# A change to a kernel

A Trainium2 kernel in raw Bass. Each change is traced through the code before it is run; then its result is given, and at the end why.

## The kernel

This version passes the check below. Parts that the changes do not touch are left out, as marked.

~~~python
from contextlib import ExitStack
import concourse.bass as bass
from concourse import mybir
F32 = mybir.dt.float32
U8 = mybir.dt.uint8
I32 = mybir.dt.int32
U32 = mybir.dt.uint32
ALU = mybir.AluOpType
ACT = mybir.ActivationFunctionType
AX_X = mybir.AxisListType.X
P = 128
D = 128
KT = 4
BLOCK = P * KT
# ... lines 15 to 19 left out
TW = 132
T0W = 136
ONE, AS, AD, MAP = 128, 129, 130, 132
XB, NA, GB = 0, D, T0W
# ... lines 24 to 29 left out
RING = 16
# ... lines 31 to 33 left out
        self.eng, self.sem, self.base, self.per, self.k = eng, sem, i * per, per, 0
# ... lines 35 to 48 left out
        self.n, self.i, self.m, self.s2, self.s4, self.t4 = n, i, m, m % 2, m % 4, i + m // 4
class Pass:
# ... lines 51 to 58 left out
    def sb(self, name, shape, dt=F32):
        return self.ctx.enter_context(self.nc.sbuf_tensor(f"{self.name}_{name}", shape, dt))
    def ps(self, name, banks=1):
        return self.ctx.enter_context(self.nc.psum_tensor(f"{self.name}_{name}", [P, 512] if banks == 1 else [P, banks, 512], F32))
    def sem(self, name):
        self.owned.append(self.nc.alloc_semaphore(f"{self.name}_{name}"))
        return self.owned[-1]
    def sems(self, name, n):
        return [self.sem(f"{name}{k}") for k in range(n)]
# ... lines 68 to 76 left out
def done(eng, sem, b, back=0):
    if not isinstance(b.n, int) or b.n >= back:
        eng.wait_ge(sem, b.n + (1 - back))
def landed(eng, sems, b, back=0, each=16):
    if not isinstance(b.n, int) or b.n >= back:
        eng.wait_ge(sems[b.s4], (b.t4 + (1 if back == 0 else 0)) * each)
# ... lines 83 to 87 left out
def times(eng, steps, n, loop=True):
    steps = [(s[0], s[1], s[2] if len(s) > 2 else n) for s in steps]
    lo = max(max(lag for _, lag, _ in steps) + 4, PEEL)
    hi = min(lag + k for _, lag, k in steps if lag + k > lo)
    rounds = max((hi - lo) // 4, 0) if loop else 0
    def at_time(t, i=None, m=0):
        for step, lag, k in steps:
            if i is not None:
                if lag + k > lo:
                    step(Block(t - lag, i, m - lag))
            elif 0 <= t - lag < k:
                step(Block(t - lag, 0, t - lag))
    for t in range(lo):
        at_time(t)
    if rounds:
        with eng.Fori(0, rounds) as i:
            for u in range(4):
                at_time(i * 4 + (lo + u), i, lo + u)
    for t in range(lo + rounds * 4, max(lag + k for _, lag, k in steps)):
        at_time(t)
class Weights:
    def __init__(self, kn, q):
        self.kn = kn
# ... lines 111 to 119 left out
        kn, a, ld = self.kn, self.kn.a, self.ld
# ... lines 121 to 143 left out
    def vector(self, v, pa, pc):
        kn, W, Wt, brow, ln, mean, beta_mean, bfan = self.kn, self.W, self.Wt, self.brow, self.ln, self.mean, self.beta_mean, self.bfan
# ... lines 146 to 173 left out
        v.tensor_tensor(cg[:, 1:4, :], cg[:, 1:4, :], pc[:, 0:3 * TW].rearrange("p (l w) -> p l w", w=TW), ALU.add)
class PlainConstants:
    N_LD = 15 + 1 + 3 + 2
    def __init__(self, kn, q):
        self.kn = kn
# ... lines 179 to 182 left out
        self.ld, self.ch, self.vr, self.sr, self.tr, self.st_ = (q.sem(f"plain_{n}") for n in (
            "loaded", "steps", "variance_ready", "deviation_ready", "rows_ready", "stored"))
    def load(self, sp):
        kn, a, ld = self.kn, self.kn.a, self.ld
# ... lines 187 to 199 left out
        kn = self.kn
# ... lines 201 to 208 left out
        kn, br, lw, bb, B, nbb, tc, b2, m, bn, mv, rs = (self.kn, self.br, self.lw, self.bb, self.B, self.nbb, self.tc, self.b2, self.m, self.bn,
                                                         self.mv, self.rs)
# ... lines 211 to 250 left out
class Kernel:
    def __init__(self, nc, a, out, N, E):
        self.nc, self.a, self.out = nc, a, out
        self.C = C = -(-E // BLOCK) * KT
        self.G = C // KT
        self.NBLK = -(-N // BLOCK)
        self.NP = self.NBLK * BLOCK
        self.K = K = C
        self.KG = self.G
        self.HALF = K // 2
        self.ND = K * P
        assert self.HALF <= P and K % 2 == 0 and self.NBLK % 2 == 0 and self.NP // P % (2 * C // KT) == 0
    def dram(self, name, shape, dt=F32):
        return self.nc.dram_tensor(name, shape, dt, kind="Internal").ap()
    def dense_at(self, ap, n, f0=0, f1=None):
        v = ap[0:self.NP, f0:f1 if f1 else ap.shape[1]]
        return v.rearrange("(b p k) d -> b p k d", p=P, k=KT)[bass.ds(n, 1)].rearrange("b p k d -> (b p) k d")
    def z_at(self, n):
        return self.zd[bass.ds(n, 1)].rearrange("b p n -> (b p) n")
    def slot_at(self, ap, base, n, f0=0, f1=None):
        v = ap[base:base + self.ND, f0:f1 if f1 else ap.shape[1]]
        return v.rearrange("(b p k) d -> b p k d", p=P, k=KT)[bass.ds(n, 1)].rearrange("b p k d -> (b p) k d")
    def build(self):
        nc, C, K, NP, ND, HALF, KG = self.nc, self.C, self.K, self.NP, self.ND, self.HALF, self.KG
        self.rec_s = self.dram("records", (1 + ND + 1, REC))
        self.rec_d = self.rec_s[1:1 + ND]
        self.same_d = self.dram("same_as_before", (ND,), U8)
# ... lines 278 to 283 stand in the diff
        self.rt = [None] + [self.dram(f"rel_rows{l}", (ND + P, D)) for l in (1, 2)]
        self.ry = [self.dram(f"rel_y{l}", (ND, D)) for l in (0, 1)]
        self.st = [self.dram(f"sage_rows{l}", (NP + ND, D)) for l in range(3)]
        self.hTs = [self.dram(f"sage_slots_t{l}", (KG, P, BLOCK)) for l in range(3)]
        self.zd = self.dram("plain_z_t", (self.NBLK, P, BLOCK))
        self.based = self.dram("base_slots", (ND, D))
        self.f = self.dram("features", (NP + ND, D))
        with ExitStack() as ctx:
# ... lines 292 to 299 left out
            self.dst_i = keep("dst_i", [P, K], U32)
            self.src2_i = keep("src2_i", [P, K], U32)
            self.put_i = keep("put_i", [P, K], U32)
# ... lines 303 to 306 left out
            with ExitStack() as gat:
# ... lines 308 to 314 left out
                self.row01 = gat.enter_context(nc.sbuf_tensor("row01", [1, 2, K], F32))
                self.Wg = gat.enter_context(nc.sbuf_tensor("Wg", [P, 4, TW], F32))
                self.cg = gat.enter_context(nc.sbuf_tensor("cg", [P, 4, TW], F32))
                self.Gc = gat.enter_context(nc.sbuf_tensor("Gc", [P, D], F32))
                self.g3 = gat.enter_context(nc.sbuf_tensor("g3", [P, D], F32))
# ... lines 320 to 326 stand in the diff
                    self.order()
                    self.graph()
                    self.dense0()
                self.H = gat.enter_context(nc.sbuf_tensor("H", [P, K, T0W], F32))
                self.lt = gat.enter_context(nc.sbuf_tensor("logit_terms", [P, 2, K], F32))
# ... lines 332 to 362 left out
    def run_in(self, q, *streams):
        block = q.block()
        @block.sync
        def _(sp):
            times(sp, in_turn(s.sync(sp) for s in streams), self.KG)
# ... lines 368 to 374 left out
        def _(pe):
            times(pe, in_turn(s.tensor(pe) for s in streams), self.KG)
            for s in streams:
                s.last_tensor(pe)
        @block.scalar
        def _(act):
            times(act, in_turn(s.scalar(act) for s in reversed(streams)), self.KG)
        @block.vector
        def _(v):
# ... lines 384 to 392 stand in the diff
        NJ = NP // P
        with Pass(self.nc, "rec") as q:
            rec = q.sb("rec", [P, C, REC])
            raw = q.sb("raw", [P, 3, C], I32)
# ... lines 397 to 409 left out
            wld, ld, eld = q.sem("weights_in"), q.sem("loaded"), q.sems("edges_in", 4)
            idr, wt, wtk, vm, vk = (q.sem(n) for n in ("ident_ready", "we_turned", "we_kept", "vte_made", "vte_kept"))
            tr, tk, dm, dk = (q.sem(n) for n in ("edges_turned", "edges_kept", "dots_made", "dots_kept"))
            snz, snr, mpz, mpr, recz, recr, st_ = (q.sem(n) for n in ("ends_zeroed", "ends_ready", "map_zeroed", "map_ready", "rec_zeroed", "rec_ready", "stored"))
# ... lines 414 to 417 left out
            def _(sp):
# ... lines 419 to 424 left out
                def load(b):
                    done(sp, tr, b, 4)
                    sp.dma_start(ea[:, b.s4, :, :], e_v[bass.ds(b.n, 1)].rearrange("g p k d -> (g p) k d")).then_inc(eld[b.s4], 16)
                def store(b):
                    sp.wait_ge(recr, 1)
                    done(sp, dk, b)
                    rows = self.rec_d.rearrange("(g k p) w -> g p k w", k=KT, p=P)[bass.ds(b.n, 1)].rearrange("g p k w -> (g p) k w")
                    sp.dma_start(rows, rec[:, bass.ds(b.n * KT, KT), :]).then_inc(st_, 16)
# ... lines 433 to 435 left out
                times(sp, [(load, 0), (store, 4)], G)
                self.weights.load(sp)
                self.plain_constants.load(sp)
                sp.wait_ge(st_, 16 * (G + 2))
            @block.scalar
            def _(act):
                act.wait_ge(snr, 2)
                for j, r in enumerate((0, 1 + ND)):
                    act.dma_start(rec_s[r:r + 1], sent[0:1, j, :]).then_inc(st_, 16)
                act.wait_ge(wt, 1)
                act.activation(weT[:, :, :].rearrange("p l d -> p (l d)"), psw[:, :], ACT.Copy).then_inc(wtk, 1)
                def keep_edges(b):
# ... lines 448 to 457 stand in the diff
                pool.wait_ge(idr, 1)
                pool.affine_select(out=ident[:, :], in_=ident[:, :], compare_op=ALU.not_equal, fill=1.0,
                                   base=0, pattern=[[-1, P]], channel_multiplier=1).then_inc(idr, 1)
                pool.wait_ge(mpz, 1)
                pool.iota(self_map[:, :, 0], [[1, NJ]], base=0, channel_multiplier=NJ, allow_small_or_imprecise_dtypes=True).then_inc(mpr, 1)
                pool.wait_ge(mpz, 2)
                for k in range(KT):
                    pool.iota(self.mapv[:, :, k, 0], [[BLOCK, self.KG]], base=NP + k, channel_multiplier=KT, allow_small_or_imprecise_dtypes=True)
            @block.tensor
            def _(pe):
# ... lines 468 to 489 left out
                times(pe, [(turn, 0), (dots, 1)], G)
# ... lines 491 to 493 left out
            def _(v):
# ... lines 495 to 515 left out
                def keep_dots(b):
                    done(v, dm, b)
                    v.tensor_copy(rec[:, bass.ds(b.n * KT, KT), R_TE:R_TE + 4],
                                  psd[b.s2][:, :].rearrange("p (k n) -> p k n", k=KT)[:, :, 0:4]).then_inc(dk, 1)
                times(v, [(keep_dots, 0)], G)
                v.memset(self.mapv[:, :, :, :], 0.0).then_inc(mpz, 1)
# ... lines 522 to 529 left out
    def order(self):
        a, C, G, ident, rec_d = self.a, self.C, self.G, self.ident, self.rec_d
        moved = self.dram("records_moved", (C * P, REC))
        with Pass(self.nc, "order") as q:
# ... lines 534 to 536 left out
            rank_i = q.sb("rank_i", [P, C], U32)
            local = q.sb("local", [P, BLOCK])
            row_i = q.sb("row_i", [P, BLOCK], I32)
            row = q.sb("row", [P, BLOCK])
            before = q.sb("before", [P, BLOCK])
# ... lines 542 to 544 left out
            ix = q.sb("ix", [P, 1], U32)
            io, fl = q.sem("numbers_ready"), q.sem("ranks_ready")
            row_in, row_used, ch, ixr, rec_in, put, gate, mvd, num, vgate = (q.sem(n) for n in ("row_in", "row_used", "steps", "index_ready", "record_in",
                                                                                   "record_put", "gate", "records_moved", "numbers_less", "vector_gate"))
            block = q.block()
            @block.sync
            def _(sp):
                unordered = sp.value_load(self.flag[0:1, 0:1], min_val=0, max_val=1)
                with sp.If(unordered > 0):
                    with sp.Fori(0, G) as g:
                        sp.wait_ge(row_used, g + 1)
                        sp.dma_start(row_i[:, :], a["dst_rows"][bass.ds(g * BLOCK, BLOCK)].partition_broadcast(P)).then_inc(row_in, 16)
                    def bring(c):
                        sp.wait_ge(put, c * 16)
                        sp.dma_start(rec[:, :], rec_d[bass.ds(c * P, P), :]).then_inc(rec_in, 16)
# ... lines 560 to 566 left out
            def _(pool):
                pool.iota(number[:, :], [[P, C]], base=0, channel_multiplier=1, allow_small_or_imprecise_dtypes=True).then_inc(io, 1)
                pool.iota(local[:, :], [[1, BLOCK]], base=0, channel_multiplier=0, allow_small_or_imprecise_dtypes=True).then_inc(io, 1)
                bound = pool.to_reg(C * P - 1)
                unordered = pool.value_load(self.flag[0:1, 0:1], min_val=0, max_val=1)
                with pool.If(unordered > 0):
                    with pool.Fori(0, C) as c:
                        pool.wait_ge(ixr, c + 1)
                        pool.sem_inc(gate, 1)
                        pool.wait_ge(rec_in, c * 16 + 16)
                        pool.sem_inc(gate, 1)
                        pool.indirect_dma_start(moved, bass.IndirectOffsetOnAxis(ix[:, 0:1], 0), rec[:, :], None,
                                                bounds_check=bound, oob_is_err=False).then_inc(put, 16)
            @block.vector
            def _(v):
# ... lines 582 to 588 left out
                with v.If(unordered > 0):
                    v.sem_inc(row_used, 1)
                    with v.Fori(0, G) as g:
                        v.wait_ge(row_in, g * 16 + 16)
                        v.tensor_copy(row[:, :], row_i[:, :]).then_inc(row_used, 1)
                        v.wait_ge(row_used, g + 2)
                        v.sem_inc(vgate, 1)
                        with v.Fori(0, C) as c:
                            st = Chain(v, ch, g * C + c, 5)
                            st.base = st.base + 10
                            d_, n_, r_ = own[:, bass.ds(c, 1)], number[:, bass.ds(c, 1)], rank[:, bass.ds(c, 1)]
                            st.run(v.tensor_scalar(before[:, :], local[:, :], n_, None, ALU.is_lt))
                            st.mark(v.scalar_tensor_tensor(hit[:, 0, :], row[:, :], d_, before[:, :], ALU.is_equal, ALU.mult))
                            st.run(v.tensor_scalar(hit[:, 1, :], row[:, :], d_, None, ALU.is_lt))
                            st.run(v.tensor_reduce(got[:, :], hit[:, :, :].rearrange("p a n -> p (a n)"), AX_X, ALU.add))
                            st.run(v.tensor_tensor(r_, r_, got[:, :], ALU.add))
                        v.tensor_scalar(number[:, :], number[:, :], float(-BLOCK), None, ALU.add).then_inc(num, 1)
# ... lines 606 to 608 left out
                    def index(c):
                        v.wait_ge(put, c * 16)
                        v.tensor_copy(ix[:, :], rank_i[:, bass.ds(c, 1)]).then_inc(ixr, 1)
# ... lines 612 to 614 left out
    def graph(self):
        K, KG, HALF, ND, ident, rec_s = self.K, self.KG, self.HALF, self.ND, self.ident, self.rec_s
        RW = P + 2
        with Pass(self.nc, "graph") as q:
            rl = q.sb("rl", [HALF, 2, RW, REC])
            d = q.sb("d", [HALF, 2, RW])
            before = q.sb("before", [HALF, 2, P], U8)
# ... lines 622 to 637 left out
            pf = [q.ps(f"f{k}") for k in range(3)]
# ... lines 639 to 641 left out
            er, et, cr, ct, ohr, mr = (q.sem(n) for n in ("ends_ready", "ends_turned", "carries_ready", "carries_turned", "kinds_ready", "map_rows_ready"))
            block = q.block()
            by_row = lambda ap: ap.rearrange("(g r p) -> r g p", g=2, p=P)
            pt, pa, pc_ = pr[:, 0, :], pr[:, 1, :], pr[:, 2, :]
# ... lines 646 to 658 stand in the diff
                    rows = bass.AP(rec_s.tensor, rec_s.offset + g * HALF * P * REC, [[P * REC, HALF], [1, RW * REC]])
                    sp.dma_start(rl[:, g, :, :].rearrange("r m w -> r (m w)"), rows).then_inc(ld, 16)
                sp.wait_ge(sbr, 1)
                sp.dma_start(by_row(self.same_d), before[:, :, :]).then_inc(sbst, 16)
# ... lines 663 to 672 left out
            def _(pe):
                self.weights.tensor(pe, pt, pa, pc_)
                pe.wait_ge(fr, 1)
                def flip(src_of, bank, half):
                    for g in range(2):
                        o = half * K + g * HALF
                        mm = pe.transpose(pf[bank][:, o:o + HALF], src_of(g), ident[0:HALF, 0:HALF])
# ... lines 680 to 718 left out
            def _(v):
# ... lines 720 to 732 left out
                st.run(v.tensor_scalar(put[:, :, :], re[:, :, :], float(SKIP), None, ALU.mult))
# ... lines 734 to 749 left out
                st.run(last)
                st.run(v.drain())
                st.run(v.tensor_copy(ends[:, 0:5, :], F[:, :, :, P - 1]))
                v.sem_inc(er, 1)
# ... lines 754 to 761 stand in the diff
                v.memset(crow[:, :, 0:1], 0.0)
                for b in range(3):
                    v.tensor_copy(rowv[:, 2 * b:2 * b + 2, :].rearrange("o f c -> o (f c)"), pr[0:1, b, 0:2 * K])
                st.run(v.tensor_copy(rowv[:, 6, :], pr[0:1, 3, 0:K]))
# ... lines 766 to 774 left out
                v.tensor_copy(terms[:, 0, 0:2, :].rearrange("p l c -> p (l c)"), pf[0][:, 0:2 * K])
                st.run(v.tensor_copy(terms[:, 0, 2:4, :].rearrange("p l c -> p (l c)"), pf[1][:, 0:2 * K]))
# ... lines 777 to 799 left out
                for n in range(8):
                    last = v.scalar_tensor_tensor(kind[:, n, :, :], mine[:, :, :, R_TYPE], float(n), fill[:, 1], ALU.is_equal, ALU.mult)
                last.then_inc(ohr, 1)
                v.wait_ge(ft, 3)
                v.tensor_copy(terms[:, 1, 0:2, :].rearrange("p l c -> p (l c)"), pf[0][:, 0:2 * K])
                st.run(v.tensor_copy(terms[:, 1, 2:4, :].rearrange("p l c -> p (l c)"), pf[1][:, 0:2 * K]))
                v.sem_inc(tmr, 1)
# ... lines 807 to 819 stand in the diff
        FULL = GB + TW
        with Pass(self.nc, "x") as q:
# ... lines 822 to 833 stand in the diff
                def load(b):
                    done(sp, xm, b, 4)
# ... lines 836 to 843 stand in the diff
            @block.gpsimd
            def _(pool):
                self.place_in_map(pool, self.EARLY, K)
                for j in range(RING):
                    pool.wait_ge(self.placed[j], len(range(j, K, RING)) * 16)
            @block.tensor
            def _(pe):
# ... lines 851 to 856 left out
                def product(b):
                    done(pe, tk, b)
                    done(pe, om, b, 2)
                    for k in range(KT):
                        mm = pe.matmul(pM[b.s2][:, k // 2, (k % 2) * TW:(k % 2 + 1) * TW], xT[:, b.s2, k * P:(k + 1) * P], self.Wg[:, 0, :], start=True, stop=True)
                    mm.then_inc(mm_, 1)
                times(pe, [(turn, 0), (product, 1)], NBLK)
            @block.scalar
            def _(act):
                def keep(b):
                    done(act, tr, b)
                    done(act, mm_, b, 2)
                    act.activation(xT[:, b.s2, :], pT[b.s2][:, :], ACT.Copy).then_inc(tk, 1)
# ... lines 870 to 875 stand in the diff
                    landed(v, stored, b, 4)
                    for h in range(2):
                        last = v.tensor_tensor(row[:, b.s4, 2 * h:2 * h + 2, GB:FULL], pM[b.s2][:, h, 0:2 * TW].rearrange("p (k w) -> p k w", k=2),
                                               spread(self.cg[:, 0, :], 2), ALU.add)
                    last.then_inc(om, 1)
                def centre(b):
                    done(v, om, b)
                    v.tensor_copy(row[:, b.s4, :, NA:GB], fan(na[:, bass.ds(b.n * KT, KT)], GB - NA))
                    for k in range(KT):
                        last = v.scalar_tensor_tensor(row[:, b.s4, k, XB:XB + D], x[:, b.s4, k, :], row[:, b.s4, k, GB + MEAN:GB + MEAN + 1], self.b3[:, :], ALU.add, ALU.add)
                    last.then_inc(xm, 1)
                times(v, [(centre, 2), (out, 1)], NBLK)
    def end_norm(self, q):
        e = {n: q.sb(n, s) for n, s in (("xx", [P, 4, KT, D]), ("v", [P, 4, KT, D]), ("bn", [P, 2, KT, 6]), ("mv", [P, 4, KT, 2]),
                                        ("sd2", [P, 2, KT]), ("r2", [P, 4, KT]), ("nb", [P, 4, KT]))}
        xin = q.sems("x_in", 4)
        gr, va, bs, ag, s2, rr2, gate, nb, nm = (q.sem(n) for n in ("gamma_done", "x_added", "stats_made", "aggregated", "deviation2_ready",
                                                                 "scale2_ready", "gate", "shift_ready", "normed"))
        return e, xin, gr, va, bs, ag, s2, rr2, gate, nb, nm
    def end_steps(self, parts, y_of, rr, y_ready, r_ready, x_at, stored, gamma_row):
        e, xin, gr, va, bs, ag, s2, rr2, gate, nb, nm = parts
# ... lines 897 to 901 left out
        def gamma(v):
            def step(b):
# ... lines 904 to 907 left out
                else:
                    landed(v, stored, b, 4)
# ... lines 910 to 926 left out
        def aggregate(v):
            def step(b):
                done(v, bs, b)
                done(v, nm, b, 4)
                v.sem_inc(gate, 1)
# ... lines 932 to 952 left out
        def norm(act):
            o = e.get("o", e["v"])
            def step(b):
                done(act, nb, b)
                if o is not e["v"] and stored:
                    landed(act, stored, b, 4)
# ... lines 959 to 963 left out
    def soft(self, l):
        K, HALF, ident, H = self.K, self.HALF, self.ident, self.H
        with Pass(self.nc, f"soft{l}") as q:
# ... lines 967 to 986 left out
            def _(v):
# ... lines 988 to 994 left out
                if l == 0:
                    v.tensor_copy(self.idx[:, :], H[:, 0:K, MAP])
# ... lines 997 to 1042 left out
    def slots(self, l):
        K, KG, NP, ND, ident, H, HALF = self.K, self.KG, self.NP, self.ND, self.ident, self.H, self.HALF
        end = l == 3
        with Pass(self.nc, f"d{l}") as q:
# ... lines 1047 to 1054 left out
            hin, stored = q.sems("rows_in", 4), q.sems("stored", 4)
            ow, um, tr, scn, sq, ssm, vr, sdm, rrd = (q.sem(n) for n in ("own_weighed", "weighed", "turned", "summed", "squares_made", "squares_summed",
                                                                        "variance_ready", "deviation_ready", "scale_ready"))
            if end:
# ... lines 1059 to 1061 left out
                xin = q.sems("x_in", 4)
# ... lines 1063 to 1078 left out
            def _(sp):
# ... lines 1080 to 1082 left out
                def store(b):
                    if end:
                        done(sp, nm, b)
                        sp.dma_start(self.slot_at(self.n0, NP, b.n), n0[:, b.s4]).then_inc(stored[b.s4], 16)
                    else:
                        done(sp, om, b)
                        sp.dma_start(self.slot_at(self.tab[l + 1], NP, b.n), res[:, b.s4]).then_inc(stored[b.s4], 16)
# ... lines 1090 to 1093 left out
                for j in range(4):
                    sp.wait_ge(stored[j], len(range(j, KG, 4)) * 16)
# ... lines 1096 to 1144 left out
            def _(act):
# ... lines 1146 to 1166 left out
                def heads(b):
                    done(act, om, b)
                    act.activation(self.asad[:, bass.ds(b.n * KT, KT), :], res[:, b.s4, :, AS:AD + 1], ACT.Copy).then_inc(ac, 1)
# ... lines 1170 to 1182 left out
            def _(v):
# ... lines 1184 to 1224 left out
                def variance(b):
                    done(v, ssm, b)
                    done(v, sdm, b, 4)
                    v.tensor_tensor(ve[:, b.s4, :], pS[:, 0:KT], self.te2[:, bass.ds(b.n * KT, KT)], ALU.add).then_inc(vr, 1)
# ... lines 1229 to 1259 left out
        self.sb = keep("sage_b", [P, 3])
        self.Wl = keep("Wl", [P, 2 * D])
        self.nak = keep("nak", [P, self.NBLK * KT])
    def constants(self, relation):
        a, K, NP, ND, nc, keep = self.a, self.K, self.NP, self.ND, self.nc, self.keep
# ... lines 1265 to 1344 left out
def all_landed(eng, sems, n):
    r = len(sems)
    for j in range(r):
        eng.wait_ge(sems[j], len(range(j, n, r)) * 16)
# ... lines 1349 to 1351 left out
class RelSlots(Stream):
    def __init__(self, kn, q, l):
        self.kn, self.l, self.last = kn, l, l == 2
        self.G = q.sb("G", [P, 4, KT, D])
# ... lines 1356 to 1366 left out
        self.gin, self.ohin, self.pin = (q.sems(n, 4) for n in ("rows_in", "kinds_in", "before_in"))
        if l < 2:
            self.stored, self.ystored = q.sems("stored", 4), q.sems("y_stored", 4)
# ... lines 1370 to 1372 left out
        if self.last:
# ... lines 1374 to 1381 left out
            self.tstored, self.rstored = q.sems("turned_stored", 4), q.sems("rows_stored", 4)
            self.gate, self.xb, self.ntr, self.ntk, self.rm, self.rk = (
                q.sem(n) for n in ("store_gate", "x_beta", "out_turned", "out_kept", "rows_made", "rows_kept"))
# ... lines 1385 to 1387 left out
    def sync(self, sp):
        kn, l = self.kn, self.l
        def load(b):
            done(sp, self.mtm, b, self.Y)
            sp.dma_start(self.oh[:, b.m % self.Y, :], kn.oh_d[:, bass.ds(b.n * BLOCK, BLOCK)]).then_inc(self.ohin[b.s4], 16)
# ... lines 1393 to 1395 left out
        def load_x(b):
            done(sp, self.parts[3], b, 4)
            sp.dma_start(self.parts[0]["xx"][:, b.s4], kn.slot_at(kn.n0, kn.NP, b.n)).then_inc(self.parts[1][b.s4], 16)
# ... lines 1399 to 1401 left out
        def store(b):
            done(sp, self.um, b)
            sp.dma_start(kn.slot_at(kn.rt[l + 1], 0, b.n), self.u[:, b.s4]).then_inc(self.stored[b.s4], 16)
        def store_nT(b):
            done(sp, self.ntk, b)
            sp.sem_inc(self.gate, 1)
            sp.dma_start(kn.hTs[0][bass.ds(b.n, 1)].rearrange("b p n -> (b p) n"), self.nT[:, b.s2, :]).then_inc(self.tstored[b.s4], 16)
        def store_rows(b):
            done(sp, self.rk, b)
            sp.dma_start(kn.slot_at(kn.st[0], kn.NP, b.n), self.res[:, b.s2]).then_inc(self.rstored[b.s4], 16)
# ... lines 1412 to 1416 left out
    def gpsimd(self, pool):
        kn, l = self.kn, self.l
        table, index, n = (kn.n0, kn.idx, kn.NP + kn.ND) if l == 0 else (kn.rt[l], kn.idx2, kn.ND + P)
        bound = pool.to_reg(n - 1)
        for g in range(kn.KG):
            if g >= 4:
                pool.wait_ge(self.mtm, g - 3)
            for k in range(KT):
                c = g * KT + k
                pool.indirect_dma_start(self.G[:, g % 4, k, :], None, table, bass.IndirectOffsetOnAxis(index[:, c:c + 1], 0),
                                        bounds_check=bound, oob_is_err=False).then_inc(self.gin[g % 4], 16)
    def tensor(self, pe):
        kn, l = self.kn, self.l
# ... lines 1430 to 1461 left out
        kn, l = self.kn, self.l
# ... lines 1463 to 1495 left out
        kn, l = self.kn, self.l
# ... lines 1497 to 1544 left out
class SageSlots(Stream):
    def __init__(self, kn, q, l):
        self.kn, self.l, self.last = kn, l, l == 2
        self.G = q.sb("G", [P, 4, KT, D])
# ... lines 1549 to 1556 left out
        self.gin, self.hin, self.stored, self.tstored = (q.sems(n, 4) for n in ("rows_in", "own_in", "stored", "turned_stored"))
        (self.tr, self.scn, self.shd, self.ownm, self.zm, self.tk, self.rm, self.rk) = (
            q.sem(n) for n in ("turned", "summed", "shares_ready", "own_made", "mixed", "result_kept", "rows_made", "rows_kept"))
        if self.last:
# ... lines 1561 to 1566 left out
            self.nin = q.sems("n1_in", 4)
            self.bstored = q.sems("base_stored", 4)
# ... lines 1569 to 1572 left out
    def sync(self, sp):
        kn, l = self.kn, self.l
        def load(b):
            done(sp, self.ownm, b, 4)
            sp.dma_start(self.hT[:, b.s4, :], kn.hTs[l][bass.ds(b.n, 1)].rearrange("b p n -> (b p) n")).then_inc(self.hin[b.s4], 16)
        def load_n1(b):
            done(sp, self.zm, b, 4)
            sp.dma_start(self.n1[:, b.s4, :], kn.hTs[0][bass.ds(b.n, 1)].rearrange("b p n -> (b p) n")).then_inc(self.nin[b.s4], 16)
        def store_turned(b):
            done(sp, self.tk, b)
            sp.dma_start(kn.hTs[l + 1][bass.ds(b.n, 1)].rearrange("b p n -> (b p) n"), self.zT[:, b.m % self.R, :]).then_inc(self.tstored[b.s4], 16)
        def store(b):
            done(sp, self.rk, b)
            sp.dma_start(kn.slot_at(kn.f if self.last else kn.st[l + 1], kn.NP, b.n), self.res[:, b.s4]).then_inc(self.stored[b.s4], 16)
# ... lines 1587 to 1593 left out
    def gpsimd(self, pool):
        kn = self.kn
        bound = pool.to_reg(kn.NP + kn.ND - 1)
        for g in range(kn.KG):
            if g >= 4:
                pool.wait_ge(self.tr, g - 3)
            for k in range(KT):
                c = g * KT + k
                pool.indirect_dma_start(self.G[:, g % 4, k, :], None, kn.st[self.l], bass.IndirectOffsetOnAxis(kn.idx[:, c:c + 1], 0),
                                        bounds_check=bound, oob_is_err=False).then_inc(self.gin[g % 4], 16)
    def tensor(self, pe):
        kn, l = self.kn, self.l
# ... lines 1606 to 1645 left out
        kn, l = self.kn, self.l
# ... lines 1647 to 1684 left out
    def vector(self, v):
        kn, l = self.kn, self.l
# ... lines 1687 to 1704 left out
        def attr(b):
# ... lines 1706 to 1708 left out
            v.tensor_tensor(self.na[:, b.s4, :], self.rr[:, b.s4, :], kn.nakD[:, bass.ds(b.n * KT, KT)], ALU.mult).then_inc(self.nar, 1)
# ... lines 1710 to 1720 left out
class PathSlots(Stream):
    def __init__(self, kn, q):
        self.kn = kn
        self.G = kn.shares
# ... lines 1725 to 1741 left out
        self.gin, self.stored = q.sems("rows_in", 4), q.sems("placed", 4)
        self.zeroed, self.cst, self.lin, self.bin_ = q.sem("weights_zeroed"), q.sem("constants"), q.sem("records_in"), q.sems("base_in", 4)
# ... lines 1744 to 1749 left out
    def sync(self, sp):
        kn = self.kn
        for j in range(2):
            part = slice(j * kn.K // 4, (j + 1) * kn.K // 4)
            sp.dma_start(self.recs[:, part, :], kn.rec_d.rearrange("(c e) w -> e c w", e=P)[:, part, R_SH:R_SH + PATH]).then_inc(self.lin, 16)
# ... lines 1755 to 1762 left out
    def gpsimd(self, pool):
        kn = self.kn
        bound = pool.to_reg(kn.NP + kn.ND - 1)
        bound_o = pool.to_reg(kn.NP - 1)
        LATE = 12
        def place(g):
            pool.wait_ge(self.om, g + 1)
            for k in range(KT):
                c = g * KT + k
                pool.indirect_dma_start(kn.out, bass.IndirectOffsetOnAxis(kn.put_i[:, c:c + 1], 0), self.v[:, g % 4, k, :], None,
                                        bounds_check=bound_o, oob_is_err=False).then_inc(self.stored[g % 4], 16)
        for g in range(kn.KG):
            if g >= 2:
                pool.wait_ge(self.gin[(g - 2) % 4], ((g - 2) // 4 + 1) * 16 * KT)
            for k in range(KT):
                c = g * KT + k
                pool.indirect_dma_start(self.G[:, c, :], None, kn.f, bass.IndirectOffsetOnAxis(kn.idx[:, c:c + 1], 0),
                                        bounds_check=bound, oob_is_err=False).then_inc(self.gin[g % 4], 16)
# ... lines 1781 to 1784 left out
        for j in range(4):
            pool.wait_ge(self.stored[j], len(range(j, kn.KG, 4)) * 16 * KT)
    def tensor(self, pe):
        kn = self.kn
# ... lines 1789 to 1821 left out
    def scalar(self, act):
        kn = self.kn
        for j in range(2, 4):
            part = slice(j * kn.K // 4, (j + 1) * kn.K // 4)
            act.dma_start(self.recs[:, part, :], kn.rec_d.rearrange("(c e) w -> e c w", e=P)[:, part, R_SH:R_SH + PATH]).then_inc(self.lin, 16)
# ... lines 1827 to 1854 left out
    def vector(self, v):
        kn = self.kn
# ... lines 1857 to 1860 left out
        def pick(b):
            done(v, self.lr, b, 4)
            done(v, self.mm, b, 4)
            v.tensor_copy(self.rec[:, b.s4, :, 0:PATH], self.recs[:, bass.ds(b.n * KT, KT), :]).then_inc(self.rp, 1)
        def products(b):
# ... lines 1866 to 1869 left out
            v.tensor_tensor(self.t3[:, :, :].rearrange("p k (u m) -> p k u m", m=3), self.G[:, bass.ds(b.n * KT, KT), MUL:].rearrange("p k (u m) -> p k u m", m=3), sh, ALU.mult).then_inc(self.a1, 1)
        def scalars(b):
            done(v, self.mm, b, 1)
            v.tensor_tensor(self.g0[:, :, :], self.G[:, bass.ds(b.n * KT, KT), 0:MUL], self.w[:, b.s2, :, MUL:2 * MUL], ALU.mult).then_inc(self.a2, 1)
# ... lines 1874 to 1877 left out
        def messages(b):
            done(v, self.tr, b, 2)
            v.tensor_tensor(self.msg[:, b.s2, :, 0, :], self.G[:, bass.ds(b.n * KT, KT), :], self.U[:, b.s2], ALU.mult)
# ... lines 1881 to 1892 left out
        def alpha(b):
            done(v, self.wm, b)
            done(v, self.vm, b, 2)
            v.tensor_tensor(self.al[:, b.s2, :].rearrange("p (h k) -> p h k", h=2), self.pw[:, :, D:2 * (D + 1):D + 1],
                            kn.kk[:, bass.ds(b.n * KT, KT)].rearrange("p (h k) -> p h k", h=2), ALU.mult).then_inc(self.alm, 1)
        def mix(b):
# ... lines 1899 to 1901 left out
            landed(v, self.stored, b, 4, 16 * KT)
# ... lines 1903 to 1914 left out
    def __init__(self, kn, q, l, banks=None):
        self.kn, self.l = kn, l
        HALF, K = kn.HALF, kn.K
# ... lines 1918 to 1928 left out
        kn, HALF, ident, pA, pB = self.kn, self.kn.HALF, self.kn.ident, self.pA, self.pB
# ... lines 1930 to 1947 left out
        kn, K, HALF, pA, pB = self.kn, self.kn.K, self.kn.HALF, self.pA, self.pB
# ... lines 1949 to 1972 left out
def gather_rows(kn, pool, got, table, index, rows, width, before=()):
    K, bound = kn.K, pool.to_reg(rows - 1)
    for c in range(K):
# ... lines 1976 to 1978 left out
        if c >= RING and c % TURN == 0:
            for j in range(c % RING, c % RING + TURN):
                pool.wait_ge(got[j], c // RING * 16)
        pool.indirect_dma_start(kn.H[:, c, 0:width], None, table, bass.IndirectOffsetOnAxis(index[:, c:c + 1], 0),
                                bounds_check=bound, oob_is_err=False).then_inc(got[c % RING], 16)
# ... lines 1984 to 2004 stand in the diff
            act.wait_ge(self.dgot[g.s4], (g.t4 + 1) * 16 * KT)
            act.activation(kn.asad[:, bass.ds(g.n * KT, KT), :], dg[:, g.s4, :, GB + AS:GB + AD + 1], ACT.Copy).then_inc(self.heads_kept, 1)
            act.activation(kn.naD[:, bass.ds(g.n * KT, KT)], dg[:, g.s4, :, NA], ACT.Copy).then_inc(self.attr_kept, 1)
        return [(keep_heads, 2, kn.KG)]
    def gpsimd(self, pool):
        kn = self.kn
        last_row = pool.to_reg(kn.NP - 1)
        for g in range(kn.KG):
            if g >= 4:
                pool.wait_ge(self.dput[g % 4], g // 4 * 16)
                pool.wait_ge(self.heads_kept, g - 3)
# ... lines 2016 to 2023 stand in the diff
    def slots_in(self, eng):
        for s, n in self.ends():
            eng.wait_ge(s, n)
    def last_tensor(self, pe):
# ... lines 2028 to 2032 left out
class Rows(Stream):
    def __init__(self, kn, q, l, banks):
        self.kn, self.l = kn, l
        self.got = q.sems("edge_rows_in", RING)
# ... lines 2037 to 2040 left out
    def gpsimd(self, pool):
        kn = self.kn
        gather_rows(kn, pool, self.got, kn.tab[self.l], kn.idx, kn.NP + kn.ND, TW)
# ... lines 2044 to 2051 left out
class PlainLayers(Stream):
    GAP = 2
    WORK = ((3, 4), (2, 2), (1, 0))
    def __init__(self, kn, q):
        self.kn = kn
        self.hx = q.sb("hx", [P, 4, KT, D])
        self.res = {l: q.sb(f"res{l}", [P, 4, KT, TW]) for l in (1, 2, 3)}
# ... lines 2059 to 2063 left out
        self.hin = q.sems("rows_in", 4)
        self.stored = {l: q.sems(f"stored{l}_", 4) for l in (1, 2, 3)}
# ... lines 2066 to 2078 left out
    def bank_free(self, pe, sems, b, j):
        turn, e = b.n + self.WORK[j][1], j - 2
        while True:
            l, behind = self.WORK[e % 3]
            n = turn + e // 3 - behind
            if not isinstance(n, int) or 0 <= n < self.kn.NBLK:
                pe.wait_ge(sems[l], n + 1)
# ... lines 2086 to 2098 left out
    def sync(self, sp):
        kn = self.kn
        def load(b):
            done(sp, self.sq[1], b, 4)
            done(sp, self.tr[1], b, 4)
            sp.dma_start(self.hx[:, b.s4], kn.dense_at(kn.t0w, b.n, GB, GB + D)).then_inc(self.hin[b.s4], 16)
        def store(b, l, j):
            done(sp, self.om[l], b)
            sp.dma_start(kn.dense_at(kn.tab[l], b.n), self.res[l][:, b.s4]).then_inc(self.stored[l][b.s4], 16)
        return [(load, 0, kn.NBLK)] + self.each(store, 2) + self.ends()
    def stores_landed(self, sp):
        for l in (1, 2, 3):
            all_landed(sp, self.stored[l], self.kn.NBLK)
    def tensor(self, pe):
        kn = self.kn
# ... lines 2114 to 2119 left out
        def product(b, l, j):
            done(pe, self.tk[l], b)
            self.bank_free(pe, self.om, b, j)
            for k in range(KT):
                mm = pe.matmul(self.pM[self.bank(b, j)][:, k // 2, (k % 2) * TW:(k % 2 + 1) * TW], self.hT[l][:, b.s2, k * P:(k + 1) * P], kn.Wg[:, l, :],
# ... lines 2125 to 2129 left out
        kn = self.kn
# ... lines 2131 to 2152 left out
        kn = self.kn
# ... lines 2154 to 2175 left out
class Plain(Stream):
    def __init__(self, kn, q, lo, n):
        self.kn, self.lo, self.n = kn, lo, n
# ... lines 2179 to 2188 left out
        self.hin, self.xin, self.nst = (q.sems(f"pl_{name}", 4) for name in ("rows_in", "x_in", "n0_stored"))
        self.sst = [q.sems(f"pl_rows{j}_stored", 2) for j in range(3)]
        self.zst = q.sems("pl_z_stored", 2)
        self.gate = q.sem("pl_gate")
# ... lines 2193 to 2203 left out
    def pair_landed(self, eng, sems, b):
        if not isinstance(b.n, int) or b.n >= 2:
            eng.wait_ge(sems[b.s2], (b.i * 2 + b.m // 2) * 16)
    def sync(self, sp):
        kn = self.kn
# ... lines 2209 to 2211 left out
        def load_x(b):
            done(sp, self.on_normed, b, 4)
            sp.dma_start(self.xx[:, b.s4], self.rows(kn.t0w, b, XB, XB + D)).then_inc(self.xin[b.s4], 16)
# ... lines 2215 to 2231 left out
        kn = self.kn
# ... lines 2233 to 2268 left out
        kn, eps = self.kn, self.kn.eps_c[:, 0:1]
# ... lines 2270 to 2319 left out
    def vector(self, v):
        kn = self.kn
# ... lines 2322 to 2344 left out
        def aggregate(b):
            done(v, self.on_stats, b)
            done(v, self.on_shift, b, 4)
            v.sem_inc(self.gate, 1)
# ... lines 2349 to 2380 left out
class PlainEnd(Stream):
    def __init__(self, kn, q, lo, n):
        self.kn, self.lo, self.n = kn, lo, n
# ... lines 2384 to 2390 left out
        self.zin, self.ost, self.fst = q.sems("pe_z_in", 4), q.sems("pe_out_stored", 2), q.sems("pe_features_stored", 2)
        self.gate = q.sem("pe_gate")
# ... lines 2393 to 2397 left out
    def pair_landed(self, eng, sems, b):
        if not isinstance(b.n, int) or b.n >= 2:
            eng.wait_ge(sems[b.s2], (b.i * 2 + b.m // 2) * 16)
    def rows(self, ap, b):
        return self.kn.dense_at(ap, b.n + self.lo)
    def sync(self, sp):
        kn = self.kn
# ... lines 2405 to 2410 left out
        def store_out(b):
            done(sp, self.on_result, b)
            sp.sem_inc(self.gate, 1)
# ... lines 2414 to 2419 left out
        kn = self.kn
# ... lines 2421 to 2437 left out
        kn, eps = self.kn, self.kn.eps_c[:, 0:1]
# ... lines 2439 to 2469 left out
    def vector(self, v):
        kn = self.kn
# ... lines 2472 to 2489 left out
        def attr(b):
            done(v, self.on_scale_z, b)
            done(v, self.on_features, b, 4)
            v.tensor_tensor(self.nar[:, b.s4, :], self.rrz[:, b.s4, :], kn.nak[:, bass.ds((b.n + self.lo) * KT, KT)], ALU.mult).then_inc(self.on_attr, 1)
# ... lines 2494 to 2509 left out
def kernel(**inputs):
# ... lines 2511 to 2515 left out
    N, E = t["x"].shape[0], t["src"].shape[0]
    C = -(-E // BLOCK) * KT
    NP = -(-N // BLOCK) * BLOCK
# ... lines 2519 to 2578 left out
~~~

## The check

Each version is built for the chip and then run in the instruction-level simulator with its race detector on. The run must end, and the outputs must be finite and agree with the reference within bounds. A version can fail by a data race, a semaphore race, a deadlock, NaN or inf, wrong values, a read of memory that it has not written, or a refusal by the build. The simulator fills memory that was never written with NaN and refuses most reads of bytes that still belong to an earlier tile. The race detector takes semaphore waits and drains, with what follows from them, as order. Queue order serves between TensorE's matmuls and transposes, except in the row-tile case below; on another engine it does not order a compute instruction's write after an earlier compute instruction's read, whatever the distance. It also counts as data races, when nothing orders them, two engines on one PSUM bank and 32-partition quadrant, reads included; two matmuls from different row tiles of one tiling mode into one bank and quadrant; and two Pool instructions in which different Q7 cores both read or both write the same 16 partitions, the cores being counted from each operand's start partition. A wait on an engine's compute instruction covers its earlier compute instructions. Most reads of SBUF or PSUM bytes last written under another tensor's name are refused, padding included.

## Change 1, to the kernel above

~~~diff
--- before.py
+++ after.py
@@ -278,6 +278,7 @@
         self.terms_d = self.dram("logit_terms_of_edges", (2, 4, P, K))
         self.t0w = self.dram("gat_rows0", (NP, 2 * T0W))
         self.d0 = self.dram("slot_rows0", (ND, 2 * T0W))
+        self.map_d = self.dram("node_map", (NP, 4))
         self.tab = [None] + [self.dram(f"gat_rows{l}", (NP + ND, TW)) for l in range(1, 4)]
         self.n0 = self.dram("n0_rows", (NP + ND, D))
         self.oh_d = self.dram("kinds", (8, ND))
@@ -320,7 +321,7 @@
                 with Pass(nc, "early") as early:
                     self.b3, self.mapv = early.sb("b3", [P, D]), early.sb("mapv", [P, KG, KT, 4])
                     self.flag, self.own_i = early.sb("flag", [1, 1], I32), early.sb("own_i", [P, C], I32)
-                    self.mput, self.placed = early.sb("mput", [P, K], U32), early.sems("map_placed", RING)
+                    self.placed = early.sems("map_placed", RING)
                     self.self_map, self.self_mapped = early.sb("self_map", [P, NP // P, 4]), early.sem("self_map_stored")
                     self.weights, self.plain_constants = Weights(self, early), PlainConstants(self, early)
                     self.records()
@@ -384,9 +385,6 @@
             times(v, in_turn(s.vector(v) for s in streams), self.KG)
             for s in streams:
                 s.last_vector(v)
-    def store_self_map(self, act, columns):
-        NJ = self.NP // P
-        act.dma_start(self.t0w.rearrange("(p j) w -> p j w", j=NJ)[:, columns, GB + MAP:GB + MAP + 4], self.self_map[:, columns, :]).then_inc(self.self_mapped, 16)
     def records(self):
         a, C, G, K, NP, rec_s, ident = self.a, self.C, self.G, self.K, self.NP, self.rec_s, self.ident
         ND = self.ND
@@ -448,10 +446,10 @@
                     done(act, tr, b)
                     done(act, dm, b, 2)
                     act.activation(eaT[:, b.s2, :], psE[b.s2][:, :], ACT.Copy).then_inc(tk, 1)
-                def store_map(b):
-                    act.wait_ge(mpr, 1)
-                    self.store_self_map(act, bass.ds(b.n * (NJ // 2 // G), NJ // 2 // G))
-                times(act, [(keep_edges, 0), (store_map, 1)], G)
+                times(act, [(keep_edges, 0)], G)
+                act.wait_ge(mpr, 1)
+                act.dma_start(self.map_d.rearrange("(p j) w -> p j w", j=NJ), self_map[:, :, :]).then_inc(self.self_mapped, 16)
+                act.wait_ge(self.self_mapped, 16)
             @block.gpsimd
             def _(pool):
                 pool.memset(ident[:, :], 0.0).then_inc(idr, 1)
@@ -646,13 +644,11 @@
             @block.gpsimd
             def _(pool):
                 pool.wait_ge(mr, 1)
-                pool.wait_ge(self.self_mapped, 16 * (self.G + 1))
                 self.place_in_map(pool, 0, self.EARLY)
             @block.scalar
             def _(act):
                 self.weights.scalar(act, pt)
                 self.plain_constants.scalar(act)
-                self.store_self_map(act, slice(self.NP // P // 2, self.NP // P))
             @block.sync
             def _(sp):
                 for g in range(2):
@@ -754,8 +750,7 @@
                 v.wait_ge(ft, 1)
                 v.tensor_scalar(self.src2_i[:, :], pf[0][:, K:2 * K], 2.0, 1.0, ALU.mult, ALU.add)
                 v.tensor_copy(self.dst_i[:, :], pf[1][:, 0:K])
-                v.tensor_scalar(self.mput[:, :], pf[1][:, K:2 * K], float(2 * T0W // 4), float((GB + MAP) // 4), ALU.mult, ALU.add).then_inc(mr, 1)
-                v.tensor_copy(self.put_i[:, :], pf[1][:, K:2 * K])
+                v.tensor_copy(self.put_i[:, :], pf[1][:, K:2 * K]).then_inc(mr, 1)
                 st.run(v.tensor_copy(self.rend[:, :], pf[2][:, 0:K]))
                 v.sem_inc(fk, 1)
                 v.wait_ge(et, 1)
@@ -807,13 +802,12 @@
                 v.tensor_copy(self.shareD[:, :], pf[2][:, 0:K])
     EARLY = 24
     def place_in_map(self, pool, first, end):
-        pieces = self.t0w.rearrange("n (q w) -> (n q) w", w=4)
-        bound = pool.to_reg(self.NP * 2 * T0W // 4 - 1)
+        bound = pool.to_reg(self.NP - 1)
         for c in range(first, end):
             if c >= RING and c % TURN == 0:
                 for j in range(c % RING, c % RING + TURN):
                     pool.wait_ge(self.placed[j], c // RING * 16)
-            pool.indirect_dma_start(pieces, bass.IndirectOffsetOnAxis(self.mput[:, c:c + 1], 0), self.mapv[:, c // KT, c % KT, :], None,
+            pool.indirect_dma_start(self.map_d, bass.IndirectOffsetOnAxis(self.put_i[:, c:c + 1], 0), self.mapv[:, c // KT, c % KT, :], None,
                                     bounds_check=bound, oob_is_err=False).then_inc(self.placed[c % RING], 16)
     def dense0(self):
         a, K, NP, NBLK, ident = self.a, self.K, self.NP, self.NBLK, self.ident
@@ -822,12 +816,12 @@
             x = q.sb("x", [P, 4, KT, D])
             na = q.sb("na", [P, NBLK * KT])
             xT = q.sb("xT", [P, 2, KT * P])
-            row = q.sb("row", [P, 4, KT, FULL])
+            row = q.sb("row", [P, 4, KT, 2 * T0W])
             pT = [q.ps(f"T{j}") for j in range(2)]
             pM = [q.ps(f"M{j}", 2) for j in range(2)]
             xin, stored = q.sems("rows_in", 4), q.sems("stored", 4)
             tr, tk, mm_, om, xm = (q.sem(n) for n in ("turned", "turned_kept", "product_made", "result_ready", "x_ready"))
-            nin = q.sem("attr_in")
+            nin, padded = q.sem("attr_in"), q.sem("row_ends_zeroed")
             block = q.block()
             @block.sync
             def _(sp):
@@ -836,8 +830,9 @@
                     sp.dma_start(x[:, b.s4], self.dense_at(a["x"], b.n)).then_inc(xin[b.s4], 16)
                 def store(b):
                     done(sp, xm, b)
-                    sp.dma_start(self.dense_at(self.t0w, b.n, 0, FULL), row[:, b.s4]).then_inc(stored[b.s4], 16)
+                    sp.dma_start(self.dense_at(self.t0w, b.n), row[:, b.s4]).then_inc(stored[b.s4], 16)
                 sp.dma_start(na[:, :], a["node_vec1"]).then_inc(nin, 16)
+                sp.wait_ge(padded, 1)
                 times(sp, [(load, 0), (store, 4)], NBLK)
                 for j in range(4):
                     sp.wait_ge(stored[j], len(range(j, NBLK, 4)) * 16)
@@ -870,6 +865,7 @@
                 times(act, [(keep, 0)], NBLK)
             @block.vector
             def _(v):
+                v.memset(row[:, :, :, FULL:2 * T0W], 0.0).then_inc(padded, 1)
                 v.wait_ge(nin, 16)
                 def out(b):
                     done(v, mm_, b)
@@ -1984,21 +1980,30 @@
     for j in range(RING):
         pool.wait_ge(got[j], len(range(j, K, RING)) * 16)
 class FirstRows(Stream):
+    PIECES = 28
     def __init__(self, kn, q):
         self.kn = kn
         self.dg = kn.H[:, kn.K - 8 * KT:kn.K, :].rearrange("p c w -> p (c w)").rearrange("p (r k w) -> p r k w", r=4, k=KT)
         self.heads_kept, self.attr_kept = q.sem("heads_kept"), q.sem("attr_kept")
         self.gate = q.sem("store_gate")
         self.dgot, self.dput, self.got = q.sems("slot_rows_in", 4), q.sems("slot_rows_stored", 4), q.sems("edge_rows_in", RING)
+        self.map, self.map_in, self.map_spread = q.sb("node_map", [P, kn.NP // P, 4]), q.sem("node_map_in"), q.sem("node_map_spread")
         self.logits = Logits(kn, q, 0)
     def sync(self, sp):
         kn, dg = self.kn, self.dg
         self.logits.sync(sp)
+        NJ = kn.NP // P
+        part = NJ // self.PIECES
+        sp.dma_start(self.map[:, :, :], kn.map_d.rearrange("(p j) w -> p j w", j=NJ)).then_inc(self.map_in, 16)
+        def spread_map(b):
+            sp.wait_ge(self.map_in, 16)
+            columns = bass.ds(b.n * part, part)
+            sp.dma_start(kn.t0w.rearrange("(p j) w -> p j w", j=NJ)[:, columns, GB + MAP:GB + MAP + 4], self.map[:, columns, :]).then_inc(self.map_spread, 16)
         def store_slots(g):
             sp.wait_ge(self.dgot[g.s4], (g.t4 + 1) * 16 * KT)
             sp.sem_inc(self.gate, 1)
             sp.dma_start(kn.slot_at(kn.d0, 0, g.n), dg[:, g.s4]).then_inc(self.dput[g.s4], 16)
-        return [(store_slots, 1, kn.KG)]
+        return [(store_slots, 1, kn.KG), (spread_map, 1, self.PIECES)]
     def scalar(self, act):
         kn, dg = self.kn, self.dg
         def keep_heads(g):
@@ -2016,8 +2021,9 @@
                 pool.wait_ge(self.attr_kept, g - 3)
             for k in range(KT):
                 c = g * KT + k
-                pool.indirect_dma_start(self.dg[:, g % 4, k, :], None, kn.t0w, bass.IndirectOffsetOnAxis(kn.dst_i[:, c:c + 1], 0),
+                pool.indirect_dma_start(self.dg[:, g % 4, k, 0:GB + TW], None, kn.t0w, bass.IndirectOffsetOnAxis(kn.dst_i[:, c:c + 1], 0),
                                         bounds_check=last_row, oob_is_err=False).then_inc(self.dgot[g % 4], 16)
+        pool.wait_ge(self.map_spread, 16 * self.PIECES)
         gather_rows(kn, pool, self.got, kn.t0w.rearrange("n (q w) -> (n q) w", q=2), kn.src2_i, 2 * kn.NP, T0W, self.ends())
     def ends(self):
         return [(self.dput[j], len(range(j, self.kn.KG, 4)) * 16) for j in range(4)] + [(self.heads_kept, self.kn.KG), (self.attr_kept, self.kn.KG)]
~~~

### Trace

1. Hunks in the diff's order.
 - `build`: DRAM `map_d` (NP, 4) is added.
 - "early" pass: SBUF `mput` is removed, `placed` stays.
 - `store_self_map` is removed.
 - `records`, scalar: the per-group `store_map` goes. One DMA `self_map` → `map_d` comes after the loop, with a wait for `self_mapped` at 16.
 - `graph`: Pool loses a wait on `self_mapped`, scalar loses the second half of the self map. `mput` goes, and `mr` now rides on the `put_i` copy.
 - `place_in_map`: it scatters into `map_d` by `put_i`, bound NP-1.
 - `dense0`: `row` widens from 268 to 272 columns, with a memset of the pad, `padded`, an SP wait and whole-row stores.
 - `FirstRows`: new `map`, `map_in`, `map_spread`, step `spread_map` (28 pieces), the destination gather cut to `0:GB + TW`, and a Pool wait before `gather_rows`.

2. Widths. T0W = 136, so a `t0w` row has 272 columns. GB = 136, TW = 132, MAP = 132. GB+TW = 268 and GB+MAP = 268, so the map occupies 268:272 and the rest 0:268. `FULL` = 268. Adjacent ranges, no overlap.

3. `records`. Is `self_map` ready when stored? `act.wait_ge(mpr, 1)` follows the iota's `then_inc(mpr, 1)`, which itself waits on `mpz`. The zeroing of the other three columns stands in unprinted lines; the old store read all four columns behind the same wait on `mpr`. The destination view `(p j) w` is [128, NJ, 4], the source is the same shape, both on SP/ACT-legal memory. Moving the store after `times` makes ACT wait later than before, so no new cycle can come through `keep_edges`. The wait at 16 is the full DMA increment, and the only one now made on that semaphore.

4. `graph`. Removing `pool.wait_ge(self.self_mapped, 16 * (self.G + 1))` would leave scatter against self-map store unordered, except that ACT already waited for 16 inside the records block, before the later pass begins. The first scatter waits for `mr`, carried by the `put_i` copy that writes the index it reads. `put_i` is U32 and already serves as an index with bound NP-1 in `PathSlots.place`. Rows to be skipped carry `re * SKIP`; the same bound drops them there. Columns 0 to 23 run in graph and 24 to K-1 in dense0, where Pool waits for `len(range(j, K, RING)) * 16` on each of 16 semaphores. Every scatter has therefore landed before the layer pass reads `map_d`.

5. `dense0`. Is the pad written before the store? The memset covers all four slots of 268:272, and SP waits for `padded` at 1 before its loop. The vector steps write XB..136 and 136:268. Slot 0 then holds all 272 columns at store 0, and slot 0 at block 4 keeps its pad, with `landed(v, stored, b, 4)` guarding only the columns that are rewritten. The row costs 4·4·4·4 = 256 more bytes per partition, a small growth.

6. `spread_map`. SP reads `self.map` after `map_in` at 16. With P·NJ rows and `part = NJ // 28`, the pieces are 0, 1, …, 27 at columns 0, part, …, 27·part. Full cover needs NJ divisible by 28; the printed assertion gives NJ divisible by 2G, and G depends on an input size that is not printed. That stays open. The total for `map_spread` is 16·28, waited on only at its end, so partial increments of several DMAs in flight cannot satisfy it early.

7. Could Pool and SP block each other? Pool gathers group g, for g ≥ 4 waiting on `dput`, which SP's `store_slots` feeds after `dgot`. Pool waits for `map_spread` only after all KG groups, when SP needs nothing more from Pool for its store steps. The spread steps wait only on `map_in`. No cycle follows.

8. Does the spread race with the destination gathers? The spread writes `t0w` columns 268:272. The gather now has destination `self.dg[:, g % 4, k, 0:GB + TW]`, 268 wide, from rows of 272. The bytes moved per row are 0:268, if the length follows the destination. How the builder treats a destination narrower than the row is not shown, and the Trainium skill does not say. The later edge gather of full rows sits behind `map_spread`.

9. Who now writes `dg` columns 268:272? `dg` is a view of `H`, rearranged to `p r k w` with w = 8·KT·136/(4·KT) = 272. Group 0 lands in r = 0, k = 0..3, columns 0:268 only. Then SP runs for g = 0: wait `dgot[0]` at 64, then `sp.dma_start(kn.slot_at(kn.d0, 0, g.n), dg[:, g.s4])`. `slot_at` has its default f1, so `d0` is taken at all 272 columns and the source is all 272 columns of the slot. The last four floats of each k are read.

10. Has anything written these four floats under the name `H`? `H` is allocated after the "early" pass closes, in `gat`, so its bytes are either fresh or last written under early tensors' names. Before this point the printed writers of `H` are the edge gathers, which come after all groups in Pool's program. In particular `gather_rows` receives `self.ends()`, and its gathers into the columns of `H` that `dg` views start only after the slot stores. Before the change the gather filled all 272 columns. The lines left out around the allocation could hold a memset, but none is printed, and the old full gather needed none.

11. Middle and last groups: g = 4 reuses r = 0, again 0:268, so the tail stays unwritten; g = KG-1 likewise. The fault appears at the first `store_slots` on every schedule. That no one later uses `d0` 268:272 would not help: the DMA reads the SBUF bytes themselves, and such a DMA read of unwritten bytes, padding included, is refused.

12. Weighing. The map path through `map_d`, the pad and the spread is ordered. Open points are the divisibility by 28 and the builder's handling of the narrow gather, neither decided by printed lines. The narrowed gather beside an unchanged full-width store is certain on every schedule and met at group 0. The forecast is a refused read of unwritten `H` bytes in `store_slots`.

Verdict before the run: it reads memory that it has not written, or goes out of bounds (chance of passing: 9 in 100).

### Result

The version read memory that it had not written, or went out of bounds.

~~~text
RuntimeError: Attempt to read data for sbuf tensor H (id: 109) accessed memory that's potentially conflicting with
  - rec_pair_i (line 60, 
~~~

## Trying a fix

Steps 9 to 11 found it: `store_slots` reads columns 268 to 271, which the narrowed gather no longer writes. The message names `H`, whose view `dg` is, and `rec_pair_i` as the conflicting tensor; the rest is cut. Both sides of the store must stop at `GB + TW`.

~~~diff
--- before.py
+++ after.py
@@ -2003,5 +2003,5 @@
             sp.wait_ge(self.dgot[g.s4], (g.t4 + 1) * 16 * KT)
             sp.sem_inc(self.gate, 1)
-            sp.dma_start(kn.slot_at(kn.d0, 0, g.n), dg[:, g.s4]).then_inc(self.dput[g.s4], 16)
+            sp.dma_start(kn.slot_at(kn.d0, 0, g.n, 0, GB + TW), dg[:, g.s4, :, 0:GB + TW]).then_inc(self.dput[g.s4], 16)
         return [(store_slots, 1, kn.KG), (spread_map, 1, self.PIECES)]
     def scalar(self, act):
~~~

The store now reads exactly the 268 columns that the gather writes, with the same waits and semaphore counts. Columns 268 to 271 of `d0` stay unwritten, which fails if a left-out load takes whole rows. Those columns held only the map, so a layer likely reads the head, attribute and x parts alone. Also open are the 28 pieces against NJ and whether the narrow gather is seen as touching the whole row beside the spread. A pass is more likely than not. Chance of passing: 74 in 100.

The patched version passed the check.

The pass confirms that a store of only the gathered 268 columns closes the fault; the patched version was not run on a chip. It cures the read and adds no wait. It gives up columns 268 to 271 of `d0`, and that no layer reads them was a guess at left-out lines, against which the simulator raised nothing. "Both sides of the store must stop at `GB + TW`" is too strong: zeroing those columns of `dg` before the store, with a wait, is another place to mend.

## Why change 1 failed

The deciding rule is the check's: most reads of bytes last written under another tensor's name are refused, padding included. Before the change, the full-width destination gather wrote all 272 columns of each row under `H`, and the wait on `dgot` ordered the store after it. The message names no instruction; the pass after an edit of `store_slots` alone bears out that this store was the reader.

On a chip the DMA would copy leftover bytes into four columns of each `d0` row. Whether anything uses them stands in lines left out, so harm is unclear (not run).

The trace in hindsight. Step 9 decided it, by setting 268 gathered columns against a 272-column store; step 10 named the missing writer. One wording in step 10 is too narrow: "fresh or last written under early tensors' names". The message names a tensor of the pass "rec", which is nested inside the early block. Step 10's list of the printed writers of `H` leaves out the destination gather itself, which writes `H` through `dg`, though not the four floats in question. Step 10's order of those gathers after the last slot stores rests on left-out lines of `gather_rows`, since only the argument `self.ends()` is printed. Step 6's doubt over 28 pieces and step 8's over the narrow gather brought no failure in the simulator: the patched version keeps both and passes. Step 8's "edge gather of full rows" is loose: that gather takes 136-column halves of `t0w` rows, by `src2_i` in the view with `q=2`; its place behind `map_spread` is right. The trace named no second fault, and the run showed none.

To carry over. When a change narrows the write into a staging buffer, compare it with the width of every later read of that buffer, stores included, and find who writes the remaining columns under that tensor's name.
